# A change to a kernel

A Trainium2 kernel in Tile for eight cores. Each change is traced through the code before it is run; then its result is given, and at the end why.

## The inputs

From the reference program:

~~~python
kernel_name = 'mk_cond_seq_d2_seqx_r4_2e5cb8'
~~~

The reference program's inputs, by name, type and shape, before any split over the cores:

~~~text
x: bfloat16 [2, 1024, 256]
cond_2048: bfloat16 [2, 512]
mask_BxS_ff1: bfloat16 [2, 1024]
mask_BxSx1_fk1: bfloat16 [2, 1024, 1]
L0_cond_norm_w: bfloat16 [256]
L0_cond_norm_b: bfloat16 [256]
L0_cond_q_w: bfloat16 [256, 256]
L0_cond_q_b: bfloat16 [256]
L0_cond_k_w: bfloat16 [256, 256]
L0_cond_k_b: bfloat16 [256]
L0_cond_v_w: bfloat16 [256, 256]
L0_cond_v_b: bfloat16 [256]
L0_cond_emb_w: bfloat16 [512, 512]
L0_cond_emb_b: bfloat16 [512]
L0_cond_sb_norm_w: bfloat16 [256]
L0_cond_sb_norm_b: bfloat16 [256]
L0_cond_out_w: bfloat16 [256, 256]
L0_cond_out_b: bfloat16 [256]
L1_cond_ln_w: bfloat16 [256]
L1_cond_ln_b: bfloat16 [256]
L1_cond_Wq: bfloat16 [256, 256]
L1_cond_bq: bfloat16 [256]
L1_cond_Wk: bfloat16 [256, 256]
L1_cond_bk: bfloat16 [256]
L1_cond_Wv: bfloat16 [256, 256]
L1_cond_bv: bfloat16 [256]
L1_cond_W_emb: bfloat16 [512, 512]
L1_cond_b_emb: bfloat16 [512]
L1_cond_ln2_w: bfloat16 [256]
L1_cond_ln2_b: bfloat16 [256]
L1_cond_W_out: bfloat16 [256, 256]
L1_cond_b_out: bfloat16 [256]
~~~

## The kernel

This version passes the check below. Parts that the changes do not touch are left out, as marked.

~~~python
import ml_dtypes
import numpy as np
from concourse import bass, mybir
from concourse.kernels.custom_comms.operand import DstId, remote_transfer
from concourse.libnrt import PhysicalAddress, get_dma_mask_from_physical, logical_to_physical_core_id
AF = mybir.ActivationFunctionType
OP = mybir.AluOpType
AX = mybir.AxisListType
ET = mybir.EngineType
F32 = mybir.dt.float32
I32 = mybir.dt.int32
BF = mybir.dt.bfloat16
EPS = 1e-5
SHIFT = 24.0
GROUPS = [list(range(8))]
def input_shard_spec():
    return {
        "x": ("core_a", ("core_b", "hbm"), None),
        "cond_2048": ("core_a", None),
        "mask_BxS_ff1": ("core_a", None),
        "mask_BxSx1_fk1": ("core_a", None, None),
    }
def chip_of(arm):
    rank = arm.logical % 8
    phys = lambda r: logical_to_physical_core_id(arm.logical - rank + r, arm.node_id_4, trn_type="TRN2")
    assert phys(rank) == int(arm) % 128 and all(phys(r) // 8 == phys(rank) // 8 for r in range(8))
    return rank, phys(rank), phys
def run(*gens):
    res = [None] * len(gens)
    live = list(range(len(gens)))
    while live:
        for i in list(live):
            try:
                next(gens[i])
            except StopIteration as e:
                res[i] = e.value
                live.remove(i)
    return res
def stagger(first, second, extras, warm):
    order = [(0, 3), (1, 2), (3, 1), (0, 1), (1, 1), (0, 1), (1, 1), (0, 1), (1, 1), (0, 1), (2, 1), (0, 1), (2, 1), (0, 1), (1, 1), (0, 1), (1, 1)]
    order += [(0, 1), (1, 1), (0, 1), (1, 2), (0, 1), (1, 2), (0, 1), (1, 2)]
    gens = [first, second]
    for i, n in order:
        for _ in range(n):
            extras.pop(0)() if i == 2 else warm() if i == 3 else next(gens[i])
    return run(first, second)
def kernel(tc, ins, outs):
    nc = tc.nc
    x, out = ins["x"], outs[0]
    ctab = np.zeros((128, 134), np.float32)
    ctab[:, 0:128] = np.eye(128)
    for p in range(128):
        ctab[p, 128 + (p // 16) % 2] = 1.0
        ctab[p, 130 + p // 32] = 1.0
    const_dram = nc.inline_tensor(ctab.astype(ml_dtypes.bfloat16), name="ctab")
    with (
        tc.sbuf_pool(name="w", bufs=1) as wp,
        tc.sbuf_pool(name="a", bufs=2) as ap,
        tc.psum_pool(name="pss", bufs=2) as pss,
        tc.psum_pool(name="psa", bufs=2) as psa,
        tc.psum_pool(name="psm", bufs=2) as psm,
        tc.manual_schedule(engines={ET.PE, ET.Activation, ET.DVE, ET.SP, ET.Pool}),
    ):
        def bank(name, dt=F32):
            return psm.tile([128, 512] if dt == F32 else [128, 1024], dt, name=name, tag="m")
        def abank(name, dt=F32):
            return psa.tile([128, 512] if dt == F32 else [128, 1024], dt, name=name, tag="acc")
        def sbank(name, dt=F32):
            return pss.tile([128, 1024] if dt == F32 else [128, 2048], dt, name=name, tag="s")
        wq = wp.tile([128, 2, 256], BF, name="wq")
        wk = wp.tile([128, 2, 256], BF, name="wk")
        wv = wp.tile([128, 2, 256], BF, name="wv")
        ct = wp.tile([128, 134], BF, name="ct")
        pcv = lambda w: w.rearrange("(c p) n -> p c n", p=128)
        ident, par, ind = ct[:, 0:128], ct[:, 128:130], ct[:, 130:134]
        xq = [wp.tile([128, 2, 256], BF, name=f"xq{i}") for i in range(4)]
        nc.sync.dma_start(out=xq[0][:], in_=x[0].rearrange("(t p) d -> p t d", p=128))
        rows1 = wp.tile([6, 128], BF, name="rows1")
        for i, (k, eng) in enumerate([("L0_cond_norm_w", nc.scalar), ("L0_cond_norm_b", nc.sync), ("L0_cond_q_b", nc.scalar)]):
            eng.dma_start(out=rows1[2 * i:2 * i + 2, :], in_=ins[k][:].rearrange("(c p) -> c p", p=128))
        nc.scalar.dma_start(out=ct[:], in_=const_dram[:, :])
        with tc.collective(replica_groups=GROUPS, shared_outs=[t_[:] for t_ in xq[1:]], sems=3, alternate_barrier_sems=True) as cc:
            nc.gpsimd.dma_start(out=wk[:], in_=pcv(ins["L0_cond_k_w"][:, :]))
            nc.gpsimd.dma_start(out=wq[:], in_=pcv(ins["L0_cond_q_w"][:, :]))
            for arm in tc.SwitchCoreId([ET.Pool], n=256):
                rank, src, phys = chip_of(arm)
                taken, transfers = 0, []
# ... lines 88 to 98 left out
        rowsm = wp.tile([8, 128], BF, name="rowsm")
# ... lines 100 to 103 left out
        def brow(name):
            t = wp.tile([128, 256], BF, name="b_" + name)
            nc.sync.dma_start(out=t[:], in_=ins[name][:].partition_broadcast(128))
            return t
        vb = brow("L0_cond_v_b")
        rows2 = wp.tile([26, 128], BF, name="rows2")
# ... lines 110 to 118 left out
        m1row = wp.tile([2, 128], BF, name="m1row")
        nc.sync.dma_start(out=m1row[:], in_=ins["mask_BxSx1_fk1"][0, bass.ds((pid_sp & 3) * 256, 256), 0].rearrange("(t p) -> t p", p=128))
        def wload(name, nk):
            t = wp.tile([128, nk, ins[name].shape[1]], BF, name="w_" + name)
            nc.sync.dma_start(out=t[:], in_=pcv(ins[name][:, :]))
            return t
# ... lines 125 to 134 left out
        zt = wp.tile([128, 512], BF, name="zt")
        nc.vector.memset(zt[:], 0.0)
        act0 = wp.tile([1, 1], F32, name="act0")
        nc.vector.memset(act0[:], 0.0)
        nc.scalar.activation(act0[:], act0[:], AF.Exp)
        vt = wp.tile([128, 8, 16, 17], BF, name="vt")
        v1 = wp.tile([128, 2, 8, 33], BF, name="v1")
        nc.gpsimd.memset(v1[:, :, :, 32:33], 1.0)
        def g_rstd(src, name):
            s6 = ap.tile([128, 6], F32, name="s6_" + name, tag="s6", bufs=4)
            mv = ap.tile([128, 2], F32, name="mv_" + name, tag="mv", bufs=8)
            ve = ap.tile([128, 1], F32, name="ve_" + name, tag="ve", bufs=4)
            hv = ap.tile([128, 1], F32, name="hv_" + name, tag="hv", bufs=4)
            yi = ap.tile([128, 1], I32, name="yi_" + name, tag="yi", bufs=4)
# ... lines 149 to 158 left out
            for it in range(2):
                a = ap.tile([128, 1], F32, name=f"na{it}_" + name, tag="na", bufs=4)
                y2 = ap.tile([128, 1], F32, name=f"ny{it}_" + name, tag=f"ny{it}", bufs=8)
# ... lines 162 to 167 left out
        def g_norm(src, name):
            mean, rs = yield from g_rstd(src, name)
            xh = ap.tile([128, 256], BF, name="xh_" + name, tag="xh", bufs=6)
            nc.vector.tensor_scalar(xh[:], src, mean, rs, OP.subtract, OP.mult)
            yield
            return xh
        def g_bn(srcs, name):
            T = len(srcs)
            mv = wp.tile([128, T, 2], F32, name="mvb_" + name)
            s6s = []
            for t in range(T):
                s6 = ap.tile([128, 6], F32, name=f"s6b_{name}{t}", tag="s6b", bufs=4)
# ... lines 180 to 186 left out
        def pool_rstd(mv, T, name):
            sm = lambda n, dt=F32: wp.tile([128, T], dt, name=f"{n}_{name}")
            ve, hv, yi, a, nm = sm("bve"), sm("bhv"), sm("byi", I32), sm("ba"), sm("bnm")
            g = nc.gpsimd
            g.tensor_scalar(ve[:], mv[:, :, 1], EPS, None, OP.add)
            g.tensor_scalar(hv[:], mv[:, :, 1], EPS, -0.5, OP.add, OP.mult)
            g.tensor_scalar(yi[:], ve[:].bitcast(I32), -0.5, float(0x5F3759DF), OP.mult, OP.add)
            y = yi[:].bitcast(F32)
            for it in range(2):
                y2 = sm(f"by{it}")
                g.tensor_tensor(a[:], y, y, OP.mult)
                g.tensor_tensor(a[:], a[:], hv[:], OP.mult)
                g.tensor_scalar(a[:], a[:], 1.5, None, OP.add)
                g.tensor_tensor(y2[:], a[:], y, OP.mult)
                y = y2[:]
            return y
        def warm(n, name, cols=512):
            w = sbank("warm" + name)
            for _ in range(n):
                nc.tensor.matmul(w[:, 0:cols], lhsT=zt[:, 0:128], rhs=zt[:, 0:cols], start=True, stop=True)
        nw = lambda c: c1[:, c:c + 1]
        nb = lambda c: c1[:, 2 + c:3 + c]
        qb = lambda c: c1[:, 4 + c:5 + c]
        qp = wp.tile([128, 2, 2, 8, 128], BF, name="qp")
        nc.vector.memset(qp[:, 0], 0.0)
        nc.gpsimd.memset(qp[:, 1], 0.0)
        kT = wp.tile([128, 2, 8, 128], BF, name="kT")
        parb = par.unsqueeze(2).to_broadcast([128, 2, 128])
        warm(8, "0")
        c1 = wp.tile([128, 6], F32, name="c1")
        pt = bank("pt_r1", BF)
        nc.tensor.transpose(pt[:, 0:6], rows1[:], ident[0:6, 0:6])
        warm(2, "1")
        mcol = wp.tile([128, 8], F32, name="mcol")
        kw = wp.tile([128, 8], F32, name="kw")
        vbm = wp.tile([128, 8, 256], BF, name="vbm")
        xTo = [[wp.tile([128, 128], BF, name=f"xTo{t}{c}") for c in range(2)] for t in range(2)]
        def v_evac(m, pv):
            nc.vector.scalar_tensor_tensor(vt[:, m, :, 0:16], pv.rearrange("p (h d) -> p h d", h=16), mcol[:, m:m + 1], vbm[:, m, :].rearrange("p (h d) -> p h d", h=16), OP.mult, OP.add)
        def own_tp(t, xh, alloc, act):
            tp = [alloc(f"tpo{t}{c}", BF) for c in range(2)]
            for c in range(2):
                nc.tensor.transpose(tp[c][:, 0:128], xh[:, c * 128:c * 128 + 128], ident)
            if act:
                nc.scalar.activation(xTo[t][0][:], tp[0][:, 0:128], AF.Identity, bias=nb(0), scale=nw(0))
            else:
                nc.vector.tensor_scalar(xTo[t][0][:], tp[0][:, 0:128], nw(0), nb(0), OP.mult, OP.add)
            nc.scalar.activation(xTo[t][1][:], tp[1][:, 0:128], AF.Identity, bias=nb(1), scale=nw(1))
        def own_mm(t, c, w, p):
            for k in range(2):
                nc.tensor.matmul(p[:, 0:128], lhsT=w[:, k, c * 128:c * 128 + 128], rhs=xTo[t][k][:], start=k == 0, stop=k == 1)
        def own_qmm(t, c, alloc):
            pq = alloc(f"pqo{t}{c}")
            own_mm(t, c, wq, pq)
            return pq
        def own_qev(t, c, pq, split):
            q2 = ap.tile([128, 2, 128], BF, name=f"q2{t}{c}", tag="q2")
            nc.vector.scalar_tensor_tensor(q2[:], pq[:, 0:128].unsqueeze(1).to_broadcast([128, 2, 128]), qb(c), parb, OP.add, OP.mult)
            for i in range(4):
                o, s_ = qp[32 * i:32 * i + 32, t, c, 2 * i:2 * i + 2, :], q2[32 * i:32 * i + 32]
                if split[i] == "a":
                    nc.scalar.activation(o, s_, AF.Copy)
                else:
                    nc.vector.tensor_copy(o, s_)
        def own_q(t, c, alloc, split):
            own_qev(t, c, own_qmm(t, c, alloc), split)
        def own_vmm(t):
            pv = bank(f"pvo{t}")
            for k in range(2):
                nc.tensor.matmul(pv[:, 0:256], lhsT=xTo[t][k][:], rhs=wv[:, k, :], start=k == 0, stop=k == 1)
            return pv
        def own_vev(t, pv):
            v_evac(t, pv[:, 0:256])
        def g_c1():
            for _ in range(7):
                yield
            nc.vector.tensor_copy(c1[:], pt[:, 0:6])
        def masks():
            pm = abank("pt_m", BF)
            nc.tensor.transpose(pm[:, 0:8], rowsm[:], ident[0:8, 0:8])
            nc.vector.tensor_copy(mcol[:], pm[:, 0:8])
            nc.vector.tensor_scalar(kw[:], mcol[:], -1.0, 1.0e6, OP.add, OP.mult)
            nc.scalar.activation(kw[:], kw[:], AF.Exp)
        def masks2():
            nc.vector.tensor_tensor(mcol[:], mcol[:], kw[:], OP.mult)
            nc.gpsimd.tensor_copy(vt[:, :, :, 16], kw[:].unsqueeze(2).to_broadcast([128, 8, 16]))
            for m in range(2):
                nc.gpsimd.tensor_scalar(vbm[:, m, :], vb[:], mcol[:, m:m + 1], 0.0, OP.mult, OP.add)
        seq = [(p, t) for p, t in [(0, 0), (0, 1), (1, 0), (1, 1), (2, 0), (3, 0), (2, 1), (3, 1)]]
        units = [(t, 2 * p + ml, c) for p, t in seq for ml in range(2) for c in range(2)]
        NU = len(units)
        stile = {}
        acc = [None, None]
        seen = [0, 0]
        def emit_s(k):
            t, m, c = units[k]
            s = sbank(f"s{k}").rearrange("p (j a n) -> p j a n", j=2, a=4)
            stile[k] = s
            for j in range(2):
                r = slice(64 * j, 64 * j + 64)
                nc.tensor.matmul(s[:, j], lhsT=kT[r, c, m, :], rhs=qp[r, t, c, 4 * j:4 * j + 4, :], start=True, stop=True)
        def emit_exp(k):
            s = stile.pop(k)
            pe = ap.tile([128, 8, 128], BF, name=f"p{k}", tag="pe", bufs=4)
            nc.scalar.activation(pe[:].rearrange("p a n -> p (a n)"), s.rearrange("p a b n -> p (a b n)"), AF.Exp, bias=-SHIFT)
            return pe
        def emit_pv(k, pe):
            t, m, c = units[k]
            if acc[t] is None:
                acc[t] = abank(f"acc{t}")
            seen[t] += 1
            for j in range(8):
                h = 8 * c + j
                nc.tensor.matmul(acc[t][:, 17 * h:17 * h + 17], lhsT=pe[:, j, :], rhs=vt[:, m, h, :], start=seen[t] == 1 and j == 0, stop=seen[t] >= 15, skip_group_check=True)
        def xh_of(p, mv, rs, o):
            xhs = []
            for t in range(2):
                xh = ap.tile([128, 256], BF, name=f"xh_p{p}{t}", tag="xh", bufs=6)
                nc.vector.tensor_scalar(xh[:], xq[p][:, t, :], mv[:, o + t, 0:1], rs[:, o + t:o + t + 1], OP.subtract, OP.mult)
                xhs.append(xh)
            return xhs
        def vbm_of(p):
            for t in range(2):
                nc.gpsimd.tensor_scalar(vbm[:, 2 * p + t, :], vb[:], mcol[:, 2 * p + t:2 * p + t + 1], 0.0, OP.mult, OP.add)
        def g_other(p):
            gb = g_bn([xq[p][:, t, :] for t in range(2)], f"p{p}")
            next(gb)
            next(gb)
            yield
            mv = run(gb)[0]
            rs = pool_rstd(mv, 2, f"p{p}")
            yield
            vbm_of(p)
            xhs = xh_of(p, mv, rs, 0)
            yield
            yield from g_pair(p, xhs)
        def g_pair(p, xhs):
            tp = bank(f"tp{p}", BF)
            v = tp[:, 0:512].rearrange("p (c t n) -> p c t n", c=2, t=2)
            for c in range(2):
                for t in range(2):
                    nc.tensor.transpose(v[:, c, t, :], xhs[t][:, c * 128:c * 128 + 128], ident)
            xt = ap.tile([128, 2, 256], BF, name=f"xt{p}", tag="xt")
            for c in range(2):
                nc.vector.tensor_scalar(xt[:, c, :], v[:, c].rearrange("p t n -> p (t n)"), nw(c), nb(c), OP.mult, OP.add)
            yield
            for c in range(2):
                pk = bank(f"pk{p}{c}")
                for k in range(2):
                    nc.tensor.matmul(pk[:, 0:256], lhsT=wk[:, k, c * 128:c * 128 + 128], rhs=xt[:, k, :], start=k == 0, stop=k == 1)
                nc.vector.tensor_copy(kT[:, c, 2 * p:2 * p + 2, :].rearrange("p t n -> p (t n)"), pk[:, 0:256])
                yield
            for t in range(2):
                pv = bank(f"pv{p}{t}")
                for k in range(2):
                    nc.tensor.matmul(pv[:, 0:256], lhsT=xt[:, k, t * 128:t * 128 + 128], rhs=wv[:, k, :], start=k == 0, stop=k == 1)
                v_evac(2 * p + t, pv[:, 0:256])
                yield
        xh0, xh1, _ = run(g_norm(xq[0][:, 0, :], "o0"), g_norm(xq[0][:, 1, :], "o1"), g_c1())
        own_tp(0, xh0, bank, False)
        gst = g_bn([xq[1][:, t, :] for t in range(2)], "p1")
        warm(2, "2")
        pk = sbank("pko00")
        own_mm(0, 0, wk, pk)
        nc.scalar.activation(kT[:, 0, 0, :], pk[:, 0:128], AF.Copy)
        next(gst)
        own_q(0, 0, sbank, "vvva")
        own_tp(1, xh1, abank, True)
        pk = bank("pko01")
        own_mm(0, 1, wk, pk)
        nc.scalar.activation(kT[:, 1, 0, :], pk[:, 0:128], AF.Copy)
        pq01 = own_qmm(0, 1, bank)
        masks()
        own_qev(0, 1, pq01, "vvvv")
        masks2()
        next(gst)
        mv1 = run(gst)[0]
        rs1 = pool_rstd(mv1, 2, "p1")
        emit_s(0)
        for c in range(2):
            pk = abank(f"pko1{c}")
            own_mm(1, c, wk, pk)
            nc.vector.tensor_copy(kT[:, c, 1, :], pk[:, 0:128])
        pv0 = own_vmm(0)
        pq10 = own_qmm(1, 0, bank)
        emit_s(1)
        own_vev(0, pv0)
        own_qev(1, 0, pq10, "vvvv")
        pq11 = own_qmm(1, 1, abank)
        vbm_of(1)
        xhp1 = [None]
        c2 = wp.tile([128, 28], F32, name="c2")
        c2c = lambda k, c: c2[:, rix[k] + c:rix[k] + c + 1]
        m1c = c2[:, 26:28]
        sc = wp.tile([128, 4], BF, name="sc")
        kmb = wp.tile([128, 2], F32, name="kmb")
        m1k = wp.tile([128, 2], F32, name="m1k")
        k1w = wp.tile([128, 2], F32, name="k1w")
        vbm1 = wp.tile([128, 2, 256], BF, name="vbm1")
        r0 = wp.tile([128, 2, 256], F32, name="r0")
        halves = [wp.tile([128, 4], F32, name=f"hf{i}") for i in range(2)]
        def g_cond():
            pt = bank("pt_r2", BF)
            nc.tensor.transpose(pt[:, 0:26], rows2[:], ident[0:26, 0:26])
            nc.tensor.transpose(pt[:, 26:28], m1row[:], ident[0:2, 0:2])
            nc.vector.tensor_copy(c2[:], pt[:, 0:28])
            yield
            ctn = wp.tile([128, 4], F32, name="ctn")
# ... lines 395 to 399 left out
            for t in range(2):
                nc.gpsimd.tensor_tensor(r0[:, t, :], xq[0][:, t, :], ob0[:], OP.add)
            yield
            for li, (we, kb, kw_, kb2) in enumerate([(we0, "L0_cond_emb_b", "L0_cond_sb_norm_w", "L0_cond_sb_norm_b"), (we1, "L1_cond_b_emb", "L1_cond_ln2_w", "L1_cond_ln2_b")]):
# ... lines 404 to 409 left out
                e = wp.tile([128, 4], F32, name="e_" + kb)
                f = 1.0 if li else 0.5
                nc.vector.tensor_tensor(e[:], pe_[:, 0:4], c2[:, rix[kb]:rix[kb] + 4], OP.add)
                g = wp.tile([128, 4], F32, name="g_" + kb)
                hf = halves[li]
                nc.gpsimd.tensor_scalar(g[:, 0:2], e[:, 0:2], f, f, OP.mult, OP.add)
                nc.gpsimd.tensor_scalar(g[:, 2:4], e[:, 2:4], f, 0.0, OP.mult, OP.add)
                nc.gpsimd.tensor_tensor(hf[:, 0:2], g[:, 0:2], c2[:, rix[kw_]:rix[kw_] + 2], OP.mult)
                nc.gpsimd.tensor_tensor(hf[:, 2:4], g[:, 0:2], c2[:, rix[kb2]:rix[kb2] + 2], OP.mult)
                nc.gpsimd.tensor_tensor(hf[:, 2:4], hf[:, 2:4], g[:, 2:4], OP.add)
                yield
        allg = [wp.tile([128, 8, 256], BF, name=f"allg{t}") for t in range(2)]
        r01 = wp.tile([128, 2, 256], F32, name="r01")
        mean256 = wp.tile([128, 128], BF, name="mean256")
        nc.gpsimd.memset(mean256[:], 1.0 / 256)
        lnbb = wp.tile([128, 2, 128], BF, name="lnbb")
        wsc = {w: wp.tile([128, 2, 256], BF, name=f"wsc{w}") for w in "kv"}
        wfc = {w: wp.tile([128, 2, 256], BF, name=f"wfc{w}") for w in "kv"}
        bvf = wp.tile([128, 256], F32, name="bvf")
        def g_fold():
            for w, src in (("k", wk1), ("v", wv1)):
                for c in range(2):
                    nc.gpsimd.tensor_scalar(wsc[w][:, c, :], src[:, c, :], c2c("L1_cond_ln_w", c), 0.0, OP.mult, OP.add)
            for c in range(2):
                nc.gpsimd.tensor_copy(lnbb[:, c, :], c2c("L1_cond_ln_b", c).to_broadcast([128, 128]))
            yield
            for w in "kv":
                pc = bank("pc_" + w)
                for c in range(2):
                    nc.tensor.matmul(pc[:, 0:256], lhsT=mean256[:], rhs=wsc[w][:, c, :], start=c == 0, stop=c == 1)
                nc.vector.tensor_tensor(wfc[w][:], wsc[w][:], pc[:, 0:256].unsqueeze(1).to_broadcast([128, 2, 256]), OP.subtract)
                yield
            pb = bank("pb_v")
# ... lines 443 to 446 left out
            for t in range(2):
                nc.gpsimd.tensor_tensor(r01[:, t, :], r0[:, t, :], bo1[:], OP.add)
            for t in range(2):
                nc.gpsimd.memset(allg[t][:], 0.0)
            yield
        def g_tail(yv, rz, H, half, resid, wo, name, dt_out, hidden=False, silu=False):
            dh = 256 // H
            yn = ap.tile([128, 256], F32, name="yn_" + name, tag="yn")
            nc.vector.tensor_tensor(yn[:].rearrange("p (h d) -> p h d", h=H), yv, rz.unsqueeze(2).to_broadcast([128, H, dh]), OP.mult)
            yield
            xh = yield from g_norm(yn[:], name)
            if hidden:
                tp = bank("tp_" + name, BF)
                v = [tp[:, 128 * c:128 * c + 128] for c in range(2)]
            else:
                v = [sbank(f"tp{c}_" + name, BF)[:, 0:128] for c in range(2)]
            hs = ap.tile([128, 2, 128], BF, name="hs_" + name, tag="hs")
            for c in range(2):
                nc.tensor.transpose(v[c], xh[:, c * 128:c * 128 + 128], ident)
            yield
            if silu:
                for c in range(2):
                    nc.scalar.activation(hs[:, c], v[c], AF.Silu, bias=half[:, 2 + c:3 + c], scale=half[:, c:c + 1])
            elif hidden:
                th = ap.tile([128, 2, 128], F32, name="th_" + name, tag="th")
                u = ap.tile([128, 2, 128], F32, name="u_" + name, tag="u")
# ... lines 473 to 476 left out
            else:
                th = ap.tile([128, 2, 128], F32, name="th_" + name, tag="th")
                u = ap.tile([128, 2, 128], F32, name="u_" + name, tag="u")
# ... lines 480 to 489 left out
            xo = ap.tile([128, 256], dt_out, name="xo_" + name, tag="xo_" + name)
# ... lines 491 to 493 left out
        rall = wp.tile([128, 50], F32, name="rall")
        def g_tail0(t, hidden):
            a = acc[t][:, 0:272].rearrange("p (h e) -> p h e", e=17)
            rz = rall[:, 16 * t:16 * t + 16]
            nc.vector.reciprocal(rz, a[:, :, 16])
            yield
            return (yield from g_tail(a[:, :, 0:16], rz, 16, halves[0], r0[:, t, :], wo0, f"t0{t}", BF, hidden))
        eqT = wp.tile([128, 2, 2, 128], BF, name="eqT")
        ek = wp.tile([128, 2, 256], BF, name="ek")
        r1 = wp.tile([128, 2, 256], F32, name="r1")
# ... lines 504 to 508 left out
        def g_front(t):
            name = f"f{t}"
            x1b, po = x1[t]
            xt = ap.tile([128, 2, 128], BF, name="xr_" + name, tag="xr")
            if t == 0:
                tp = sbank("tp_" + name, BF)
                for c in range(2):
                    nc.tensor.transpose(tp[:, 128 * c:128 * c + 128], x1b[:, c * 128:c * 128 + 128], ident)
                nc.scalar.activation(xt[:].rearrange("p c n -> p (c n)"), tp[:, 0:256], AF.Copy)
            else:
                tp = [sbank(f"tp{c}_" + name, BF) for c in range(2)]
                for c in range(2):
                    nc.tensor.transpose(tp[c][:, 0:128], x1b[:, c * 128:c * 128 + 128], ident)
                for c in range(2):
                    nc.scalar.activation(xt[:, c, :], tp[c][:, 0:128], AF.Copy)
            yield
            if t == 0:
                pfill(attp[0], 4)
            pk = bank("pk1_" + name)
            pv = (sbank if t else abank)("pv1_" + name)
            for w, p in (("k", pk), ("v", pv)):
                for k in range(2):
# ... lines 531 to 533 left out
            stat[t] = mean, rs
            nc.scalar.activation(ek[:, t, :], pk[:, 0:256], AF.Exp, bias=kmb[:, t:t + 1], scale=rs)
            yield
            nc.vector.scalar_tensor_tensor(v1[:, t, :, 0:32], pv[:, 0:256].rearrange("p (h d) -> p h d", h=8), rs, bvf[:].rearrange("p (h d) -> p h d", h=8), OP.mult, OP.add)
            yield
            for h in range(8):
                c, i = h // 4, h % 4
                nc.tensor.matmul(attp[0][32 * i:32 * i + 32, c * 33:c * 33 + 33], lhsT=ek[:, t, 32 * h:32 * h + 32], rhs=v1[:, t, h, :], start=t == 0 and c == 0, stop=t == 1, skip_group_check=True)
            yield
        def resid1(t):
            pr = ap.tile([128, 256], F32, name=f"pr{t}", tag="pr")
            nc.scalar.activation(pr[:], x1[t][1][:, 0:256], AF.Copy)
            nc.gpsimd.tensor_tensor(r1[:, t, :], pr[:], r01[:, t, :], OP.add)
        def g_q1(t):
            x1b, po = x1[t]
            mean, rs = stat[t]
            xh = ap.tile([128, 256], BF, name=f"xh_q{t}", tag="xh", bufs=6)
            nc.vector.tensor_scalar(xh[:], x1b[:], mean, rs, OP.subtract, OP.mult)
            yield
            tp = [bank(f"tq{t}", BF)] * 2 if t == 0 else [sbank(f"tq{c}_{t}", BF) for c in range(2)]
            xt = ap.tile([128, 2, 128], BF, name=f"xtq{t}", tag="xtq")
            for c in range(2):
                nc.tensor.transpose(tp[c][:, 128 * c:128 * c + 128], xh[:, c * 128:c * 128 + 128], ident)
            for c in range(2):
                if c or not t:
                    nc.scalar.activation(xt[:, c], tp[c][:, 128 * c:128 * c + 128], AF.Identity, bias=c2c("L1_cond_ln_b", c), scale=c2c("L1_cond_ln_w", c))
                else:
                    nc.vector.tensor_scalar(xt[:, c], tp[c][:, 128 * c:128 * c + 128], c2c("L1_cond_ln_w", c), c2c("L1_cond_ln_b", c), OP.mult, OP.add)
            yield
            pq = [bank(f"pq1_{t}")] * 2 if t == 0 else [bank(f"pq1_{t}{c}") for c in range(2)]
            for c in range(2):
                for k in range(2):
                    nc.tensor.matmul(pq[c][:, 128 * c:128 * c + 128], lhsT=wq1[:, k, c * 128:c * 128 + 128], rhs=xt[:, k, :], start=k == 0, stop=k == 1)
            for c in range(2):
                nc.scalar.activation(eqT[:, c, t, :], pq[c][:, 128 * c:128 * c + 128], AF.Exp, bias=c2c("L1_cond_bq", c))
            yield
        def sums_q():
            pz = sbank("pz")
            for t in range(2):
                for c in range(2):
                    nc.tensor.matmul(pz[:, 8 * t + 4 * c:8 * t + 4 * c + 4], lhsT=eqT[:, c, t, :], rhs=ind, start=True, stop=True)
            return pz
        def g_a():
            x1[0] = yield from g_tail0(0, True)
            yield from g_front(0)
        plan = {}
        def put(k0, g, n):
            for i in range(n):
                plan.setdefault(k0 + i, []).append(g)
# ... lines 583 to 589 left out
        def fill(t):
            for o, n in ((272, 240), (272, 64)):
                nc.tensor.matmul(acc[t][:, o:o + n], lhsT=zt[:, 0:128], rhs=zt[:, 0:n], start=False, stop=False, skip_group_check=True)
        def pfill(tile, n, first=False):
            for i in range(n):
                nc.tensor.matmul(tile[:, 256:512], lhsT=zt[:, 0:128], rhs=zt[:, 0:256], start=first and i == 0, stop=False, skip_group_check=True)
        def step(g, n=1):
            for _ in range(n):
                next(g)
        ga = None
        for k in range(NU):
            pe = emit_exp(k)
            if k == 23:
                emit_pv(k, pe)
            if k + 2 < NU:
                emit_s(k + 2)
            if k != 23:
                emit_pv(k, pe)
            if k < 23:
                for g in plan.get(k, []):
                    next(g, None)
            if k == 0:
                pv1 = own_vmm(1)
                own_vev(1, pv1)
                own_qev(1, 1, pq11, "vvvv")
                xhp1[:] = xh_of(1, mv1, rs1, 0)
            if k == 23:
                ga = g_a()
            if k == 31:
                attp[0] = abank("attp")
                pfill(attp[0], 1, True)
            if k >= 23:
                step(ga, {23: 3, 24: 4, 25: 4, 27: 1, 29: 2, 31: 4}.get(k, 0))
                for g in plan.get(k, []):
                    next(g, None)
            if k in (0, 1, 8, 9) or 23 <= k < 31:
                fill(1 if k > 10 else 0)
            if k == 30:
                fill(1)
                fill(1)
        def g_b():
            x1[1] = yield from g_tail0(1, False)
            yield from g_front(1)
        gb = g_b()
        gq = [g_q1, g_q1]
        def merge(order):
            for w in order.split():
                i, n = w[0], int(w[1:])
                if i == "f":
# ... lines 639 to 641 left out
                elif i in "qs":
# ... lines 643 to 645 left out
                    step(gq[t], n)
                else:
                    step(ga if i == "a" else gb, n)
        resid1(0)
        merge("b1 a1 b1 a1 b1 a1 b1 a1 b1 a1 b1 a1 b1 a1 f6 q2 f4 b1 q1 b4 f4 b1 c4 a1 b1 a1 f2 b2 b2 f8 b8")
        merge("s1 b1")
        att = wp.tile([128, 66], F32, name="att")
        nc.vector.tensor_copy(att[:], attp[0][:, 0:66])
        every = wp.tile([128, 4, 66], F32, name="every")
        with tc.collective(replica_groups=GROUPS, shared_outs=[every[:]], sems=1, alternate_barrier_sems=True) as cc:
            for arm in tc.SwitchCoreId([ET.Pool], n=256):
                rank, src, phys = chip_of(arm)
# ... lines 658 to 670 left out
        asum = wp.tile([128, 2, 33], F32, name="asum")
        zs = wp.tile([128, 2], F32, name="zs")
# ... lines 673 to 676 left out
        abd = wp.tile([128, 2, 128], BF, name="abd")
        indb = ind.unsqueeze(2).to_broadcast([128, 4, 32])
        def make_abd(asum, rk):
            for c in range(2):
                nc.vector.scalar_tensor_tensor(abd[:, c, :].rearrange("p (i l) -> p i l", i=4), asum[:, c, 0:32].unsqueeze(1).to_broadcast([128, 4, 32]), rk[:, c:c + 1], indb, OP.mult, OP.mult)
        make_abd(asum, rk)
        nc.vector.reciprocal(rall[:, 32:48], pz[:, 0:16])
        fl = wp.tile([1, 1], F32, name="fl")
        fall = wp.tile([1, 8, 1], F32, name="fall")
        fint = wp.tile([1, 1], I32, name="fint")
        onec = wp.tile([128, 1], BF, name="onec")
        nc.gpsimd.memset(onec[:], 1.0)
        cl = wp.tile([128, 50], F32, name="cl")
        ok = wp.tile([128, 50], F32, name="ok")
        nc.gpsimd.tensor_scalar(cl[:], rall[:], 1e-30, 1e20, OP.max, OP.min)
        def flag0():
            nc.vector.tensor_tensor(ok[:], cl[:], rall[:], OP.is_equal)
        def flag():
            okm = wp.tile([128, 1], BF, name="okm")
            nc.vector.tensor_reduce(okm[:], ok[:], axis=AX.X, op=OP.min)
            pf = bank("pf")
            nc.tensor.matmul(pf[0:1, 0:1], lhsT=okm[:], rhs=onec[:], start=True, stop=True)
            nc.scalar.activation(fl[:], pf[0:1, 0:1], AF.Copy)
            with tc.collective(replica_groups=GROUPS, shared_outs=[fall[:]], sems=1, alternate_barrier_sems=True) as cc:
                inc = cc.remote_dma_broadcast_einops(fall[:], fl[:], remote_sem=cc.sems[0], repeat="R p f -> S p R f")
                cc.wait_inc(cc.sems[0], inc, acquire=[fall[:]])
        of = out.rearrange("b s d -> (b s) d").rearrange("(r t p) d -> t p r d", t=2, p=128)
        py = [None, None]
        def g_out(t, pre="t"):
            py[t] = abank(f"py{pre}{t}")
            for c in range(2):
                nc.tensor.matmul(py[t][:, c * 128:c * 128 + 128], lhsT=eqT[:, c, t, :], rhs=abd[:, c, :], start=True, stop=True)
            yield
            xo = yield from g_tail(py[t][:, 0:256].rearrange("p (h d) -> p h d", h=8), rzq[:, t, :], 8, halves[1], r1[:, t, :], wo1, f"{pre}1{t}", BF, silu=True)
            return xo[0]
        def slow():
            pv_ = nc.vector.partition_id()
            pl = pv_ & 4
            onesr = wp.tile([1, 128], BF, name="onesr")
            nc.vector.memset(onesr[:], 1.0)
            mrow = wp.tile([128, 4, 256], BF, name="s_mrow")
            for i in range(4):
                nc.sync.dma_start(out=mrow[:, i, :], in_=ins["mask_BxS_ff1"][0, bass.ds(((pid_sp + i) & 3) * 256, 256)].partition_broadcast(128))
            m1b = wp.tile([128, 256], BF, name="s_m1b")
            nc.sync.dma_start(out=m1b[:], in_=ins["mask_BxSx1_fk1"][0, bass.ds((pid_sp & 3) * 256, 256), 0].partition_broadcast(128))
            bqb = brow("L1_cond_bq")
            mb = wp.tile([128, 1024], F32, name="s_mb")
            nc.vector.tensor_scalar(mb[:], mrow[:].rearrange("p a b -> p (a b)"), -1.0, 1.0e6, OP.add, OP.mult)
            mb1 = wp.tile([128, 256], F32, name="s_mb1")
            nc.vector.tensor_scalar(mb1[:], m1b[:], -1.0, 1.0e6, OP.add, OP.mult)
            kk = wp.tile([128, 2, 256], F32, name="s_kk")
            x1s = []
            for t in range(2):
                nc.gpsimd.tensor_scalar(vbm1[:, t, :], bv1[:], m1c[:, t:t + 1], 0.0, OP.mult, OP.add)
            for t in range(2):
                sacc = abank(f"s_acc{t}")
                z = ap.tile([128, 16], F32, name=f"s_z{t}", tag="s_z")
                for h in range(16):
                    c, j = h // 8, (h % 8) // 4
                    r = slice(64 * j, 64 * j + 64)
                    ps = sbank(f"s_s{t}{h}")
                    for g in range(2):
                        nc.tensor.matmul(ps[:, 512 * g:512 * g + 512], lhsT=qp[r, t, c, h % 8, :], rhs=kT[r, c, 4 * g:4 * g + 4, :], start=True, stop=True)
                    sm = ap.tile([128, 1024], F32, name=f"s_m{t}{h}", tag="s_m")
                    nc.vector.tensor_tensor(sm[:], ps[:], mb[:], OP.add)
                    mx = ap.tile([128, 1], F32, name=f"s_x{t}{h}", tag="s_x")
                    nc.vector.tensor_reduce(mx[:], sm[:], axis=AX.X, op=OP.max)
                    nc.vector.tensor_scalar(mx[:], mx[:], -1.0, None, OP.mult)
                    pe = ap.tile([128, 1024], BF, name=f"s_p{t}{h}", tag="s_p")
                    nc.scalar.activation(pe[:], sm[:], AF.Exp, bias=mx[:], accum_out=z[:, h:h + 1])
                    pt_ = bank(f"s_t{t}{h}", BF)
                    for m in range(8):
                        nc.tensor.transpose(pt_[:, 128 * m:128 * m + 128], pe[:, 128 * m:128 * m + 128], ident)
                    pT = ap.tile([128, 8, 128], BF, name=f"s_pT{t}{h}", tag="s_pT")
                    nc.vector.tensor_copy(pT[:].rearrange("p m n -> p (m n)"), pt_[:])
                    for m in range(8):
                        nc.tensor.matmul(sacc[:, 16 * h:16 * h + 16], lhsT=pT[:, m, :], rhs=vt[:, m, h, 0:16], start=h == 0 and m == 0, stop=m == 7, skip_group_check=True)
                rz = ap.tile([128, 16], F32, name=f"s_rz{t}", tag="s_rz")
                nc.vector.reciprocal(rz[:], z[:])
                x1s.append(run(g_tail(sacc[:, 0:256].rearrange("p (h e) -> p h e", e=16), rz[:], 16, halves[0], r0[:, t, :], wo0, f"s0{t}", F32, True))[0][0])
                xh = run(g_norm(x1s[t][:], f"s_f{t}"))[0]
                xt = [ap.tile([128, 128], BF, name=f"s_xt{t}{c}", tag=f"s_xt{c}") for c in range(2)]
                for c in range(2):
                    tp = bank(f"s_tp{t}{c}", BF)
                    nc.tensor.transpose(tp[:, 0:128], xh[:, c * 128:c * 128 + 128], ident)
                    nc.vector.tensor_scalar(xt[c][:], tp[:, 0:128], c2c("L1_cond_ln_w", c), c2c("L1_cond_ln_b", c), OP.mult, OP.add)
                for c in range(2):
# ... lines 764 to 770 left out
                nc.vector.scalar_tensor_tensor(v1[:, t, :, 0:32], pv[:, 0:256].rearrange("p (h d) -> p h d", h=8), m1c[:, t:t + 1], vbm1[:, t, :].rearrange("p (h d) -> p h d", h=8), OP.mult, OP.add)
                pq = bank(f"s_pq{t}")
                for k in range(2):
                    nc.tensor.matmul(pq[:, 0:256], lhsT=xt[k][:], rhs=wq1[:, k, :], start=k == 0, stop=k == 1)
                q = ap.tile([128, 8, 32], F32, name=f"s_q{t}", tag="s_q")
                nc.vector.tensor_tensor(q[:].rearrange("p h d -> p (h d)"), pq[:, 0:256], bqb[:], OP.add)
                qm = ap.tile([128, 8], F32, name=f"s_qm{t}", tag="s_qm")
                nc.vector.tensor_reduce(qm[:], q[:], axis=AX.X, op=OP.max)
                nc.vector.tensor_tensor(q[:], q[:], qm[:].unsqueeze(2).to_broadcast([128, 8, 32]), OP.subtract)
                eq = ap.tile([128, 256], BF, name=f"s_eq{t}", tag="s_eq")
                nc.scalar.activation(eq[:], q[:].rearrange("p h d -> p (h d)"), AF.Exp)
                nc.vector.tensor_reduce(qm[:], eq[:].rearrange("p (h d) -> p h d", h=8), axis=AX.X, op=OP.add)
                nc.vector.reciprocal(rzq[:, t, :], qm[:])
                for c in range(2):
                    tp = bank(f"s_tq{t}{c}", BF)
                    nc.tensor.transpose(tp[:, 0:128], eq[:, c * 128:c * 128 + 128], ident)
                    nc.vector.tensor_copy(eqT[:, c, t, :], tp[:, 0:128])
                nc.gpsimd.tensor_tensor(r1[:, t, :], x1s[t][:], bo1[:], OP.add)
            def exchange(dst, src):
                with tc.collective(replica_groups=GROUPS, shared_outs=[dst[:]], sems=1) as cc:
                    inc = cc.remote_dma_broadcast_einops(dst[:], src[:], remote_sem=cc.sems[0], repeat="R p f -> S p R f")
                    cc.wait_inc(cc.sems[0], inc, acquire=[dst[:]])
            km = wp.tile([128, 2], F32, name="s_km")
            nc.vector.tensor_reduce(km[:], kk[:], axis=AX.X, op=OP.max)
            kma = wp.tile([128, 8, 2], F32, name="s_kma")
            exchange(kma, km)
            kmx = wp.tile([128, 2], F32, name="s_kmx")
            nc.vector.tensor_reduce(kmx[:], kma[:, bass.ds(pl, 4), :].rearrange("p s f -> p f s"), axis=AX.X, op=OP.max)
            nc.vector.tensor_scalar(kmx[:], kmx[:], -1.0, None, OP.mult)
            ekT = wp.tile([128, 2, 256], BF, name="s_ekT")
            for c in range(2):
                nc.scalar.activation(ekT[:, c, :], kk[:, c, :], AF.Exp, bias=kmx[:, c:c + 1])
            sat = abank("s_at")
            for t in range(2):
                tp = bank(f"s_tk{t}", BF)
                for c in range(2):
                    nc.tensor.transpose(tp[:, 128 * c:128 * c + 128], ekT[:, c, 128 * t:128 * t + 128], ident)
                nc.vector.tensor_copy(ek[:, t, :], tp[:, 0:256])
                for h in range(8):
                    c, i = h // 4, h % 4
                    nc.tensor.matmul(sat[32 * i:32 * i + 32, c * 33:c * 33 + 33], lhsT=ek[:, t, 32 * h:32 * h + 32], rhs=v1[:, t, h, :], start=t == 0 and c == 0, stop=t == 1, skip_group_check=True)
            sats = wp.tile([128, 66], F32, name="s_ats")
            nc.vector.tensor_copy(sats[:], sat[:, 0:66])
            sata = wp.tile([128, 8, 66], F32, name="s_ata")
            exchange(sata, sats)
            ss = wp.tile([128, 2, 33], F32, name="s_ss")
            nc.vector.tensor_reduce(ss[:].rearrange("p a b -> p (a b)"), sata[:, bass.ds(pl, 4), :].rearrange("p s f -> p f s"), axis=AX.X, op=OP.add)
            srk = wp.tile([128, 2], F32, name="s_rk")
# ... lines 819 to 821 left out
            sg = [wp.tile([128, 8, 256], BF, name=f"s_g{t}") for t in range(2)]
# ... lines 823 to 825 left out
        xos = stagger(g_out(0), g_out(1), [flag0, flag], lambda: pfill(py[1], 8))
        with tc.collective(replica_groups=GROUPS, shared_outs=[a_[:] for a_ in allg], sems=2, alternate_barrier_sems=True) as cc:
            for arm in tc.SwitchCoreId([ET.Pool], n=256):
                rank, src, phys = chip_of(arm)
# ... lines 830 to 839 left out
        ftot = wp.tile([1, 1], F32, name="ftot")
# ... lines 841 to 846 left out
~~~

## The check

Each version is built for the chip and then run in the instruction-level simulator with its race detector on. The run must end, and the outputs must be finite and agree with the reference within bounds. A version can fail by a data race, a semaphore race, a deadlock, NaN or inf, wrong values, a read of memory that it has not written, or a refusal by the build. The simulator fills memory that was never written with NaN and refuses most reads of bytes that still belong to an earlier tile. Tile gives a tile its slot at its first write; tiles of one tag take their slots in the order in which the code first writes them, while other ready work may be reordered; a deadlock over slots is found when the kernel is built.

## Change 1, to the kernel above

~~~diff
--- before.py
+++ after.py
@@ -207,9 +207,7 @@
         nw = lambda c: c1[:, c:c + 1]
         nb = lambda c: c1[:, 2 + c:3 + c]
         qb = lambda c: c1[:, 4 + c:5 + c]
-        qp = wp.tile([128, 2, 2, 8, 128], BF, name="qp")
-        nc.vector.memset(qp[:, 0], 0.0)
-        nc.gpsimd.memset(qp[:, 1], 0.0)
+        qz = wp.tile([128, 2, 2, 2, 128], BF, name="qz")
         kT = wp.tile([128, 2, 8, 128], BF, name="kT")
         parb = par.unsqueeze(2).to_broadcast([128, 2, 128])
         warm(8, "0")
@@ -239,17 +237,8 @@
             pq = alloc(f"pqo{t}{c}")
             own_mm(t, c, wq, pq)
             return pq
-        def own_qev(t, c, pq, split):
-            q2 = ap.tile([128, 2, 128], BF, name=f"q2{t}{c}", tag="q2")
-            nc.vector.scalar_tensor_tensor(q2[:], pq[:, 0:128].unsqueeze(1).to_broadcast([128, 2, 128]), qb(c), parb, OP.add, OP.mult)
-            for i in range(4):
-                o, s_ = qp[32 * i:32 * i + 32, t, c, 2 * i:2 * i + 2, :], q2[32 * i:32 * i + 32]
-                if split[i] == "a":
-                    nc.scalar.activation(o, s_, AF.Copy)
-                else:
-                    nc.vector.tensor_copy(o, s_)
-        def own_q(t, c, alloc, split):
-            own_qev(t, c, own_qmm(t, c, alloc), split)
+        def own_qev(t, c, pq):
+            nc.vector.scalar_tensor_tensor(qz[:, t, c], pq[:, 0:128].unsqueeze(1).to_broadcast([128, 2, 128]), qb(c), parb, OP.add, OP.mult)
         def own_vmm(t):
             pv = bank(f"pvo{t}")
             for k in range(2):
@@ -280,15 +269,15 @@
         seen = [0, 0]
         def emit_s(k):
             t, m, c = units[k]
-            s = sbank(f"s{k}").rearrange("p (j a n) -> p j a n", j=2, a=4)
+            s = sbank(f"s{k}").rearrange("p (j a e n) -> p j a (e n)", j=2, a=2, e=2)
             stile[k] = s
-            for j in range(2):
-                r = slice(64 * j, 64 * j + 64)
-                nc.tensor.matmul(s[:, j], lhsT=kT[r, c, m, :], rhs=qp[r, t, c, 4 * j:4 * j + 4, :], start=True, stop=True)
+            for i in range(4):
+                r = slice(32 * i, 32 * i + 32)
+                nc.tensor.matmul(s[:, i % 2, i // 2], lhsT=kT[r, c, m, :], rhs=qz[r, t, c].rearrange("p e n -> p (e n)"), start=True, stop=True)
         def emit_exp(k):
             s = stile.pop(k)
             pe = ap.tile([128, 8, 128], BF, name=f"p{k}", tag="pe", bufs=4)
-            nc.scalar.activation(pe[:].rearrange("p a n -> p (a n)"), s.rearrange("p a b n -> p (a b n)"), AF.Exp, bias=-SHIFT)
+            nc.scalar.activation(pe[:].rearrange("p a n -> p (a n)"), s.rearrange("p j a n -> p (j a n)"), AF.Exp, bias=-SHIFT)
             return pe
         def emit_pv(k, pe):
             t, m, c = units[k]
@@ -296,7 +285,7 @@
                 acc[t] = abank(f"acc{t}")
             seen[t] += 1
             for j in range(8):
-                h = 8 * c + j
+                h = 8 * c + 4 * (j // 2 % 2) + 2 * (j // 4) + j % 2
                 nc.tensor.matmul(acc[t][:, 17 * h:17 * h + 17], lhsT=pe[:, j, :], rhs=vt[:, m, h, :], start=seen[t] == 1 and j == 0, stop=seen[t] >= 15, skip_group_check=True)
         def xh_of(p, mv, rs, o):
             xhs = []
@@ -349,29 +338,30 @@
         pk = sbank("pko00")
         own_mm(0, 0, wk, pk)
         nc.scalar.activation(kT[:, 0, 0, :], pk[:, 0:128], AF.Copy)
+        pq00 = own_qmm(0, 0, sbank)
         next(gst)
-        own_q(0, 0, sbank, "vvva")
-        own_tp(1, xh1, abank, True)
+        own_qev(0, 0, pq00)
         pk = bank("pko01")
         own_mm(0, 1, wk, pk)
         nc.scalar.activation(kT[:, 1, 0, :], pk[:, 0:128], AF.Copy)
         pq01 = own_qmm(0, 1, bank)
+        own_qev(0, 1, pq01)
+        own_tp(1, xh1, abank, True)
+        emit_s(0)
+        emit_s(1)
+        next(gst)
         masks()
-        own_qev(0, 1, pq01, "vvvv")
         masks2()
-        next(gst)
         mv1 = run(gst)[0]
         rs1 = pool_rstd(mv1, 2, "p1")
-        emit_s(0)
         for c in range(2):
             pk = abank(f"pko1{c}")
             own_mm(1, c, wk, pk)
             nc.vector.tensor_copy(kT[:, c, 1, :], pk[:, 0:128])
         pv0 = own_vmm(0)
         pq10 = own_qmm(1, 0, bank)
-        emit_s(1)
         own_vev(0, pv0)
-        own_qev(1, 0, pq10, "vvvv")
+        own_qev(1, 0, pq10)
         pq11 = own_qmm(1, 1, abank)
         vbm_of(1)
         xhp1 = [None]
@@ -611,7 +601,7 @@
             if k == 0:
                 pv1 = own_vmm(1)
                 own_vev(1, pv1)
-                own_qev(1, 1, pq11, "vvvv")
+                own_qev(1, 1, pq11)
                 xhp1[:] = xh_of(1, mv1, rs1, 0)
             if k == 23:
                 ga = g_a()
@@ -732,11 +722,11 @@
                 sacc = abank(f"s_acc{t}")
                 z = ap.tile([128, 16], F32, name=f"s_z{t}", tag="s_z")
                 for h in range(16):
-                    c, j = h // 8, (h % 8) // 4
-                    r = slice(64 * j, 64 * j + 64)
+                    c, i = h // 8, (h % 8) // 2
+                    r = slice(32 * i, 32 * i + 32)
                     ps = sbank(f"s_s{t}{h}")
                     for g in range(2):
-                        nc.tensor.matmul(ps[:, 512 * g:512 * g + 512], lhsT=qp[r, t, c, h % 8, :], rhs=kT[r, c, 4 * g:4 * g + 4, :], start=True, stop=True)
+                        nc.tensor.matmul(ps[:, 512 * g:512 * g + 512], lhsT=qz[r, t, c, h % 2, :], rhs=kT[r, c, 4 * g:4 * g + 4, :], start=True, stop=True)
                     sm = ap.tile([128, 1024], F32, name=f"s_m{t}{h}", tag="s_m")
                     nc.vector.tensor_tensor(sm[:], ps[:], mb[:], OP.add)
                     mx = ap.tile([128, 1], F32, name=f"s_x{t}{h}", tag="s_x")
~~~

### Trace

1. Hunks in order.
 - `qp` [128,2,2,8,128] and its two memsets go; `qz` [128,2,2,2,128] arrives with no memset.
 - `own_qev` writes `qz[:, t, c]` directly; `q2`, the four copies, `own_q` and `split` go.
 - `emit_s` uses four matmuls of 32 rows instead of two of 64. `s` becomes `p j a (e n)`, tag "s", pool pss.
 - `emit_exp` flattens the new view.
 - `emit_pv` gets a new head index `h`.
 - The prologue is reordered: `own_qmm(0, 0)` earlier, `own_tp(1)` later, `emit_s(0)` and `emit_s(1)` before `masks()`.
 - The call at `k == 0` loses its split argument.
 - `slow` takes 32-row slices and reads `qz[r, t, c, h % 2, :]`.

2. `qz` without a memset: is every byte that is read also written? `scalar_tensor_tensor(qz[:, t, c], ...)` writes 128 partitions x 2 x 128, the whole slice. The mask `parb` gives zero where the parity differs, so each 32-row group holds head 2i (rows 0-15) at e=0 and head 2i+1 at e=1, with zeros elsewhere. The inputs are `pq` in PSUM, `parb` in SBUF and the pointer scalar `qb(c)`. That is one PSUM tensor input, and the two SBUF operands both start at partition 0. The output is BF in SBUF. This closes. The space shrinks: 8192 bytes per partition for `qp` become 2048 for `qz`.

3. Who writes before `emit_s(0)` and `emit_s(1)`? `units[0]` is (0,0,0) and `units[1]` is (0,0,1). They read `kT[:,0,0]`, `qz[:,0,0]`, `kT[:,1,0]` and `qz[:,0,1]`. The lines `nc.scalar.activation(kT[:, 0, 0, :], ...)`, `own_qev(0, 0, pq00)`, `nc.scalar.activation(kT[:, 1, 0, :], ...)` and `own_qev(0, 1, pq01)` all stand above. For t=1, `own_qev(1, 0, pq10)` is in the prologue and `own_qev(1, 1, pq11)` at k=0. The first t=1 unit is k=4, emitted at k=2. Closed by those lines.

4. Do slots deadlock?
 - Tag "s", two slots: warm2, pko00, pqo00, s0, s1, then s2 at k=0 after `emit_exp(0)`. pko00 and pqo00 are read above `emit_s(0)`. No other `sbank` call stands between s1 and the loop.
 - Tag "acc": tpo10, tpo11, pt_m, pko10, pko11, pqo11, acc0, the same order as before. acc0 takes the slot of pko11, whose `tensor_copy` is already issued.
 - Tag "m": tpo00, tpo01, pko01, pqo01, pvo0, pqo10, pvo1. The slot of pvo0 is freed by `own_vev(0, pv0)`.
 Nothing here forms a cycle.

5. Does the moved `own_tp(1, xh1, abank, True)` come before its readers? `own_mm(1, c, wk, pk)` is below it, as are `own_qmm(1, ...)` and `own_vmm(1)`. `xh1` comes from tag "xh" with 6 buffers, and few are live there. `masks()` still precedes `masks2()`, and `own_vev(0, pv0)` follows both. Closed.

6. Do heads still match? In `emit_s`, i writes `s[:, i % 2, i // 2]`, 256 columns each, so the flat block is 4(i%2) + 2(i//2) + e.
 - i=0: blocks 0,1, heads 0,1.
 - i=1: blocks 4,5, heads 2,3.
 - i=2: blocks 2,3, heads 4,5.
 - i=3: blocks 6,7, heads 6,7.
 In `emit_pv`, `4 * (j // 2 % 2) + 2 * (j // 4) + j % 2` gives 0,1 at j=0,1; 4,5 at j=2,3; 2,3 at j=4,5; 6,7 at j=6,7. They agree. j=0 remains the first matmul, so the single `start` of the acc bank is unchanged. The values are right.

7. Is `slow` consistent? For h=5: c=0, i=2, rows 64-95, e=1, which holds head 5. For h=15: c=1, i=3, e=1, head 7 of the chunk. Each head's `ps` uses one row tile for both banks. The next head takes the other slot, or the same one only after the `tensor_tensor` that reads it. Consistent.

8. Where do the four matmuls land in PSUM? `s` is 1024 fp32 = 4096 bytes, two banks of 2 KiB. Index j picks the bank (512 columns), and index a picks the half (256 columns, 1 KiB).
 - i=0: rows 0-31, bank 0, columns 0-255.
 - i=1: rows 32-63, bank 1, columns 0-255.
 - i=2: rows 64-95, bank 0, columns 256-511.
 - i=3: rows 96-127, bank 1, columns 256-511.
 Each output covers all 128 partitions, so all four quadrants. `start=True` at i=2 clears the written-bits of bank 0 but not its data. Nothing accumulates there, so i=0's result stands. Values alone do not break.

9. Can i=0 and i=2 write bank 0 at the same time? The 32-row slices start at 0/32/64/96, which makes four row tiles. The Trainium skill's TensorE page says matmuls on different row groups run concurrently, with starts about 4 ns apart, while 256 columns stream for over 100 ns. Between i=0 and i=2 stands only i=1, on yet another row tile, with no wait. So i=0 and i=2 overlap for nearly their whole length, and i=1 with i=3 likewise in bank 1. Disjoint columns do not help: the Trainium skill's PSUM page says that writes from different row tiles of one tiling mode into one bank × quadrant collide, with error 1004 at four or more fp32 columns per matmul, and that software must order them.

10. Does any dependency order the pair? Both are TensorE instructions on one tile, touching disjoint bytes. Tile gives two TensorE instructions queue order only, and that is stated to be insufficient exactly across row tiles. In-order start and end does not forbid overlap. The removed code wrote `s[:, j]` with rows 64j to 64j+63, so each of its two row tiles had a bank to itself. The change drops that separation from `emit_s(0)` on, and repeats the overlap in all 32 units.

11. Do neighbouring units add to this? `emit_s(1)` follows `emit_s(0)` directly but writes the other slot, hence other banks. The clash is inside each unit. The `emit_pv` matmuls contract over 128 partitions and write the acc banks, so they add none.

12. Left-out parts of `slow`, `g_cond` and `g_tail` are not needed for this. Order, head mapping, initialisation and slots all close. What stays open is the bank conflict between row tiles 0 and 2 and between 1 and 3, met first at `emit_s(0)`. It does not depend on the schedule, since the queue holds the four matmuls back to back. The forecast is a PSUM bank conflict between unordered accesses. The remaining doubt is whether the simulator treats TensorE queue order as enough; if it does, the values would come out right.

Verdict before the run: it fails with a data race (chance of passing: 27 in 100).

### Result

The version failed with a data race.

~~~text
concourse.bass_interp.WorkerRaceCondition: Worker process crashed during simulation: 3 (exit code 1), 4 (exit code 1), 7 (exit code 1)
Worker 3 raised bass_rust.PsumBankConflict: PSUM bank conflict (core 2): PE WRITE(s0_541) and the earlier PE WRITE(s0_541) both use PSUM bank 2, partitions 0-31, and nothing orders them: the earlier instruction is PE instruction #52 and engine PE is only synchronized with PE instructions through #38. PSUM collision: two Tensor Engine matmuls from different row tiles (stationary operands at SBUF partitions 0 and 64, tiling mode 32x128) write the same PSUM bank quadrant (partitions 0-127 and 0-127) without ordering. The PE array runs different row tiles of one tiling mode concurrently; on trn2 t [cut]
Prior Instruction I-542 :  PE Matmult wait:S[DVE_88]>=26 out=[dt.float32@s0_541_set:[[1024, 128], [1, 256]]] in=[dt.bfloat16@qz_442_set:[[1024, 32], [1, 256]], dt.bfloat16@kT_443_set:[[2048, 32], [1, 128]]] start_tensor_calc=True stop_tensor_calc=True tile_size=(32, 128) tile_position=(0, 0) ldweights=False  layer=timed_kernel
Current Instruction I-544 :  PE Matmult out=[dt.float32@s0_541_set+256:[[1024, 128], [1, 256]]] in=[dt.bfloat16@qz_442_set+65536:[[1024, 32], [1, 256]], dt.bfloat16@kT_443_set+131072:[[2048, 32], [1, 128]]] start_tensor_calc=True stop_tensor_calc=True tile_size=(32, 128) tile_position=(64, 0) ldweights=False  layer=timed_kernel
Prior Instruction Traceback:
File "kernel.py", line 350, in kernel
emit_s(0)
File "kernel.py", line 276, in emit_s
nc.tensor.matmul(s[:, i % 2, i // 2], lhsT=kT[r, c, m, :], rhs=qz[r, t, c].rearrange("p e n -> p (e n)"), start=True, stop=True)
~~~

## Trying a fix

Steps 8 to 10 found it: I-542 (position 0, i=0) and I-544 (position 64, i=2, offset +256) share PSUM bank 2; the message is cut. In this cure each bank of a unit gets one row tile, so units split by row-tile pair, pairing both chunks c. `g_pair` then finishes both `kT` chunks together.

~~~diff
--- before.py
+++ after.py
@@ -269,10 +269,12 @@
         seen = [0, 0]
         def emit_s(k):
-            t, m, c = units[k]
+            t, m, g = units[k]
             s = sbank(f"s{k}").rearrange("p (j a e n) -> p j a (e n)", j=2, a=2, e=2)
             stile[k] = s
-            for i in range(4):
-                r = slice(32 * i, 32 * i + 32)
-                nc.tensor.matmul(s[:, i % 2, i // 2], lhsT=kT[r, c, m, :], rhs=qz[r, t, c].rearrange("p e n -> p (e n)"), start=True, stop=True)
+            for c in range(2):
+                for j in range(2):
+                    i = 2 * g + j
+                    r = slice(32 * i, 32 * i + 32)
+                    nc.tensor.matmul(s[:, j, c], lhsT=kT[r, c, m, :], rhs=qz[r, t, c].rearrange("p e n -> p (e n)"), start=True, stop=True)
         def emit_exp(k):
             s = stile.pop(k)
@@ -281,10 +283,10 @@
             return pe
         def emit_pv(k, pe):
-            t, m, c = units[k]
+            t, m, g = units[k]
             if acc[t] is None:
                 acc[t] = abank(f"acc{t}")
             seen[t] += 1
             for j in range(8):
-                h = 8 * c + 4 * (j // 2 % 2) + 2 * (j // 4) + j % 2
+                h = 8 * (j // 2 % 2) + 4 * g + 2 * (j // 4) + j % 2
                 nc.tensor.matmul(acc[t][:, 17 * h:17 * h + 17], lhsT=pe[:, j, :], rhs=vt[:, m, h, :], start=seen[t] == 1 and j == 0, stop=seen[t] >= 15, skip_group_check=True)
         def xh_of(p, mv, rs, o):
@@ -325,5 +327,5 @@
                     nc.tensor.matmul(pk[:, 0:256], lhsT=wk[:, k, c * 128:c * 128 + 128], rhs=xt[:, k, :], start=k == 0, stop=k == 1)
                 nc.vector.tensor_copy(kT[:, c, 2 * p:2 * p + 2, :].rearrange("p t n -> p (t n)"), pk[:, 0:256])
-                yield
+            yield
             for t in range(2):
                 pv = bank(f"pv{p}{t}")
~~~

Bank j of a unit is now written only by row tile 2g+j, and its next user waits for the exp. Blocks c, e give head 8c+4g+2j+e, which `emit_pv` follows; sixteen units per t remain. The first unit of each m now needs both `kT` chunks; the moved yield supplies them no later than chunk 0 came before. Later `g_pair` steps come one earlier; the left-out plan is the main doubt, with a fault hidden by the first next. Chance of passing: 83 in 100.

The patched version passed the check.

The run confirms that the regrouped units remove the conflict and keep the outputs within bounds; the patched version was not run on a chip. It cures the fault: both matmuls of a bank use one row tile, and the compact `qz` and four 32-row tiles stay. It gives up starting a unit with only one chunk of `kT` and `qz`. The moved `yield` in `g_pair` was not tested alone, so its need is not proven.

## Why change 1 failed

The deciding rule, in the message and on the Trainium skill's PSUM page, is that two row tiles of one tiling mode may not write one bank quadrant unordered. Before the change `emit_s` wrote `s[:, j]` from rows 64j to 64j+63, so each row tile had its own bank.

A chip would be harmed: the same page measured error 1004 at four or more fp32 columns per matmul, and each output here has 256.

The trace in hindsight. The forecast was right. Steps 8 to 10 decided it, and they hold. The doubt left in step 12, whether the simulator accepts TensorE queue order as enough, is settled: it does not. The pair i=1 and i=3 is not named by the message, though the same arithmetic holds for it, and the patched version separates both pairs. The head map that step 6 checked had to change with the grouping of units. The verdict did not rest on left-out lines.

To carry over. When a matmul's contraction is cut into more row tiles, list each piece's stationary start partition beside the PSUM bank and quadrants it writes: disjoint columns and queue order do not protect two row tiles of one tiling mode in one bank quadrant.
